# A change to a kernel

A Trainium2 kernel in raw Bass. Each change is traced through the code before it is run; then its result is given, and at the end why.

## The inputs

The reference program's inputs, by name, type and shape:

~~~text
x: float32 [4, 2048, 512]
ctx_1024: float32 [4, 77, 512]
mask_BxS2_bf0: bool [4, 77]
mask_BxS2_bk1: bool [4, 77]
g_xattn: float32 [2]
g_ffn: float32 [2]
L0_xattn_conv_w: float32 [4, 512, 512]
L0_xattn_conv_b: float32 [512]
L0_ffn_weight: float32 [512, 512]
L0_ffn_bias: float32 [512]
L1_xattn_U_w: float32 [512, 512]
L1_xattn_D_param: float32 [1, 512]
L1_ffn_Wr: float32 [512, 8]
L1_ffn_W1: float32 [8, 512, 2048]
L1_ffn_W2: float32 [8, 2048, 512]
~~~

## The kernel

This version passes the check below. Parts that the changes do not touch are left out, as marked.

~~~python
import math
from contextlib import ExitStack
import concourse.bass as bass
from concourse import mybir
F32 = mybir.dt.float32
F32R = mybir.dt.float32r
BF16 = mybir.dt.bfloat16
FP8 = mybir.dt.float8e4
I32 = mybir.dt.int32
U8 = mybir.dt.uint8
ALU = mybir.AluOpType
ACT = mybir.ActivationFunctionType
AX = mybir.AxisListType
P = 128
EPS = 1e-5
def ds(start, size):
    return bass.ds(start, size)
def flamingo_two_layers(nc, x, ctx, kmask, g_xattn, g_ffn, conv_w, conv_b, ffn_w, ffn_b, u_w, d_param,
                        wr, w1, w2, out):
    B, S, D = x.shape
    L = ctx.shape[1]
    E, _, F = w1.shape
    RATE = conv_w.shape[0]
    KB = D // P
    T = 4
    G = T * P
# ... lines 27 to 30 left out
    TC = (L - RATE) // RATE + 1
    CW = TC * RATE
    KEEP_A = HALF - TC
    BLK = 32
    NB = D // BLK
    CAP = int(1.25 * N / E)
    CT = CAP // P
    NC = E * CT
    CH = 2
# ... lines 40 to 42 left out
    MAXU = 2 * E
# ... lines 44 to 50 left out
    comp_d = nc.dram_tensor("comp_d", [B * TC, D], F32, kind="Internal").ap()
# ... lines 52 to 59 left out
    with top:
        def mem(stack):
            return lambda name, shape, dt: stack.enter_context(nc.sbuf_tensor(name, shape, dt))
        def sem(name):
            return top.enter_context(nc.semaphore(name))
# ... lines 65 to 70 left out
        bank = [top.enter_context(nc.psum_tensor(f"bank{i}", [P, 512], F32)) for i in range(8)]
# ... lines 72 to 80 left out
        def tb(name, shape, dt):
            size = math.prod(shape[1:]) * {F32: 4, F32R: 4, I32: 4, BF16: 2, FP8: 1}[dt]
            smalls_size[0] += -(-size // 32) * 32
            return tok.enter_context(nc.sbuf_tensor(name, shape, dt))
# ... lines 85 to 92 left out
        gbias = tb("gbias", [P, D], F32)
# ... lines 94 to 122 left out
        xs = tb("xs", [P, T, D], F32)
# ... lines 124 to 130 left out
        uw_hi = tb("uw_hi", [P, KB, D], F32R)
        uw_lo = tb("uw_lo", [P, KB, D], F32R)
        X = tb("X", [P, T * T, D], F32)
        LATE = NG - 2
        v_sd = sem("v_sd")
        s_xs, s_x, s_uq, s_cx, s_t, s_x3, s_y, s_slot = (sem("s_" + n) for n in ("xs", "x", "uq", "cx", "t", "x3", "y", "slot"))
        g_u, g_x1, g_xb, g_xd, g_y = (sem("g_" + n) for n in ("u", "x1", "xb", "xd", "y"))
        a_n1, a_bh, a_sq, a_ch, a_uh, a_st, a_al, a_th, a_tt, a_sd, a_re, a_mc, a_md, a_lt = (
            sem("a_" + n) for n in ("n1", "bh", "sq", "ch", "uh", "st", "al", "th", "tt", "sd", "re", "mc", "md", "lt"))
        p_bt, p_bm, p_ct, p_cu, p_cs, p_cr, p_ca, p_co, p_la, p_lb, p_dp, p_lt = (
            sem("p_" + n) for n in ("bt", "bm", "ct", "cu", "cs", "cr", "ca", "co", "la", "lb", "dp", "lt"))
# ... lines 142 to 146 left out
        LN = 2 * T + 1
# ... lines 148 to 159 left out
        def wait(eng, s, value):
            if isinstance(value, int) and value <= 0:
                assert value == 0
                return
            eng.wait_ge(s, value)
# ... lines 165 to 168 left out
        def groups(t):
            if not isinstance(t, int):
                return tuple(t - n if n else t for n in range(STAGES))
            return tuple(t - n if 0 <= t - n < NG else None for n in range(STAGES))
        def pipeline(eng, body, first, end=STEPS):
# ... lines 174 to 180 left out
        with setup:
            st = mem(setup)
            cw_b = st("cw_b", [P, RATE // 2, KB, D], F32)
            wf = st("wf", [P, KB, D], F32)
            uf = st("uf", [P, KB, D], F32)
            xc = st("xc", [CW, B, D], F32)
            us, umean, unm = st("us", [P, KB], F32), st("umean", [P, KB], F32), st("unm", [P, KB], F32)
            onesr = st("onesr", [P, P], F32R)
            wr_c = st("wr_c", [P, KB, E], F32)
            cwf = st("cwf", [L, B, E], F32)
            g_raw = st("g_raw", [P, 4], F32)
            fb_raw = st("fb_raw", [P, D], F32)
            cb_raw = st("cb_raw", [P, D], F32)
            dp = st("dp", [P, KB], F32)
            km = st("km", [L, B], U8)
# ... lines 196 to 201 stand in the diff
            comp = X[0:B * TC, 3 * T, :]
            xcT = X[:, 2 * T:3 * T - 1, :].rearrange("p t d -> p (t d)")[:, 0:KB * B * CW].rearrange("p (k c) -> p k c", k=KB)
            wq8 = X[:, 3 * T - 1, :].bitcast(FP8).rearrange("p (k d) -> p k d", k=KB)
            slot0 = st("slot0", [P, NC, 2], F32)
            wab = st("wab", [P, KB * NB], F32)
            wsc = st("wsc", [P, KB * NB], F32)
            win = st("win", [P, KB * NB], F32)
            xst = st("xst", [CW, B, 6], F32)
            xmv = st("xmv", [CW, B, 2], F32)
            xln = st("xln", [CW, B], F32)
            xrs = st("xrs", [CW, B], F32)
            cx = st("cx", [L, B, D], F32)
            cxT_hi = st("cxT_hi", [P, KB, B * L], F32R)
            cxT_lo = st("cxT_lo", [P, KB, B * L], F32R)
            uqf = X[:, 3 * T + 1:4 * T, :].rearrange("p t d -> p (t d)")[:, 0:KB * B * L].rearrange("p (k l) -> p k l", k=KB)
            cx_hl = st("cx_hl", [L, B, 2, D], F32R)
            uq_hl = st("uq_hl", [P, B, 2, KB, L], F32R)
            l_gate, l_bias, l_small, l_wf, l_uf, l_cx, l_xc, l_wr = (
                sem("l_" + n) for n in ("gate", "bias", "small", "wf", "uf", "cx", "xc", "wr"))
            l_cw = [sem(f"l_cw{r}") for r in range(RATE)]
            k_pool, k_gates, k_dve = sem("k_pool"), sem("k_gates"), sem("k_dve")
            k_wdq, k_cxlo = sem("k_wdq"), sem("k_cxlo")
            k_pe, k_act = sem("k_pe"), sem("k_act")
            w_init, w_comp, w_uq, w_cx = sem("w_init"), sem("w_comp"), sem("w_uq"), sem("w_cx")
            CXP = 6
# ... lines 227 to 244 stand in the diff
                       for n, at in enumerate(banks)}
            bank_of.update({"comp": 7, "keysum": 7, "wrsum": 7, "anyk": 7, "cwr": 5})
            POOL_STEPS = 14
            def cx_width(n):
                return (min(CXP * n + CXP, KB * B) - CXP * n) * L
            def cx_turned(t, n):
                return t[:, :, :].rearrange("p k c -> p (k c)")[:, CXP * n * L:CXP * n * L + cx_width(n)]
            wr_total = bank[bank_of["wrsum"]][:, 320:320 + E]
            any_total = bank[bank_of["anyk"]][:, 352:352 + B]
            cwr_bank = bank[bank_of["cwr"]][0:L, 384:384 + B * 2 * E].rearrange("l (b w) -> l b w", b=B)
        x2T_hi = tb("x2T_hi", [P, KB, G], F32R)
        x2T_lo = tb("x2T_lo", [P, KB, G], F32R)
        up_hi = tb("up_hi", [P, KB, G], F32R)
        up_lo = tb("up_lo", [P, KB, G], F32R)
# ... lines 259 to 265 left out
        uq = tb("uq", [P, 2, KB, L], F32R)
# ... lines 267 to 286 left out
        def scratch(n):
            at = taken[0]
# ... lines 289 to 296 left out
        before = scratch((E + 1) * E)
# ... lines 298 to 308 left out
        with exp:
# ... lines 310 to 345 left out
            u_T, u_ih, u_il, u_m1, u_h = (sem("u_" + n) for n in ("T", "ih", "il", "m1", "h"))
# ... lines 347 to 360 left out
            def expert_units(eng, e):
                begin = load(eng, unit_first[:, ds(e, 1)], MAXU)
                end = load(eng, unit_first[:, ds(e + 1, 1)], MAXU, 1)
# ... lines 364 to 381 left out
            def experts_on_gpsimd(pool, last_y):
# ... lines 383 to 397 left out
                def chunk_inputs(c):
                    at = load(pool, chunk_col[:, ds(c, 1)], NC - CH)
# ... lines 400 to 404 left out
                def unit_inputs(u):
                    at = load(pool, unit_col[:, ds(u, 1)], NC - 1)
# ... lines 407 to 410 left out
                def unit(u):
# ... lines 412 to 419 left out
                    at = load(pool, unit_col[:, ds(u, 1)], NC - 1)
# ... lines 421 to 425 left out
                def chunk(c):
# ... lines 427 to 435 left out
                    at = load(pool, chunk_col[:, ds(c, 1)], NC - CH)
# ... lines 437 to 456 left out
                with pool.Fori(0, E - 1) as e:
                    begin, end = expert_units(pool, e)
# ... lines 459 to 465 left out
                begin, end = expert_units(pool, E - 1)
# ... lines 467 to 484 left out
            def experts_on_scalar(act):
# ... lines 486 to 549 left out
                def experts():
# ... lines 551 to 561 left out
                    begin, end = expert_units(act, 0)
# ... lines 563 to 569 left out
                    with act.Fori(1, E - 1) as e:
                        begin, end = expert_units(act, e)
# ... lines 572 to 577 left out
                    begin, end = expert_units(act, E - 1)
# ... lines 579 to 584 left out
            def experts_on_tensor(pe):
# ... lines 586 to 598 left out
                def unit(e, u, c):
# ... lines 600 to 629 left out
                    opening = c is None
# ... lines 631 to 685 left out
                begin, end = expert_units(pe, 0)
# ... lines 687 to 695 left out
                with pe.Fori(1, E - 1) as e:
                    begin, end = expert_units(pe, e)
# ... lines 698 to 703 left out
                begin, end = expert_units(pe, E - 1)
# ... lines 705 to 709 left out
            def experts_on_vector(dve):
                def chunk_inputs(c):
                    for i in range(CH):
                        dve.wait_ge(e_ih, c * CH + i + 1)
                        dve.tensor_tensor(inT_lo[:, :, i * P:i * P + P], tbk[i][:, :].rearrange("p (k c) -> p k c", k=KB),
                                          inT_hi[:, :, i * P:i * P + P].bitcast(F32), ALU.subtract).then_inc(e_il, 1)
                def unit_inputs(u):
                    dve.wait_ge(u_ih, u + 1)
                    dve.tensor_tensor(uT_lo[:, :, :], unit_tb[:, :].rearrange("p (k c) -> p k c", k=KB),
                                      uT_hi[:, :, :].bitcast(F32), ALU.subtract).then_inc(u_il, 1)
                def split_w2(e, f):
                    dve.wait_ge(e_h2, e * FB + f + 1)
                    dve.tensor_tensor(w2_lo[:, f, :], w2_block(f), w2_hi[:, f, :].bitcast(F32),
                                      ALU.subtract).then_inc(e_split[f % RING], 1)
                LAG = BEHIND + 2
                def opening_chunk(u):
                    for i in range(CH):
                        dve.wait_ge(o_ih, u * CH + i + 1)
                        dve.tensor_tensor(inT_lo[:, :, i * P:i * P + P], acc[i][:, :].rearrange("p (k c) -> p k c", k=KB),
                                          inT_hi[:, :, i * P:i * P + P].bitcast(F32), ALU.subtract).then_inc(o_il, 1)
                def unit(u, opening=False):
                    def turned(q):
                        dve.wait_ge(u_hh, u * NF + q + 1)
                        dve.tensor_tensor(huT_lo[:, q % 2, :, :],
                                          turned_bank[q % 2][:, :].rearrange("p (f c) -> p f c", f=FQ),
                                          huT_hi[:, q % 2, :, :].bitcast(F32), ALU.subtract).then_inc(u_hl, 1)
# ... lines 736 to 745 left out
                    dve.scalar_tensor_tensor(out=obu[:, :], in0=unit_acc[:, :], scalar=gpu[:, 0:1], in1=xgu[:, :],
                                             op0=ALU.mult, op1=ALU.add).then_inc(u_out, 1)
# ... lines 748 to 766 left out
                def first_low(which, f):
                    fs = slice(f * P, f * P + P)
                    if which == 1:
                        dve.wait_ge(e_h1, f + 1)
                        dve.wait_ge(p_cs, NG)
                        dve.tensor_tensor(w1_lo[:, :, fs], w1_block(f), w1_hi[:, :, fs].bitcast(F32),
                                          ALU.subtract).then_inc(e_split[f % RING], 1)
# ... lines 774 to 780 left out
                def experts():
# ... lines 782 to 791 left out
                    begin, end = expert_units(dve, 0)
# ... lines 793 to 800 left out
                    with dve.Fori(1, E - 1) as e:
                        begin, end = expert_units(dve, e)
# ... lines 803 to 808 left out
                    begin, end = expert_units(dve, E - 1)
                    with dve.Fori(begin, end) as u:
# ... lines 811 to 817 left out
        @block.sync
        def _(sp):
            def rows(r0, n):
                return xf[ds(r0, n), :]
            def load_group(b, q):
# ... lines 823 to 839 stand in the diff
                    wait(sp, v_x3, T * (g - 3))
                    settled(sp)
                sp.dma_start(X[:, q * T:q * T + T, :], rows(r, G).rearrange("(j p) d -> p j d", p=P)).then_inc(s_x, 16)
            def load_keys(b):
                wait(sp, p_cs, NQ * b)
                settled(sp)
                sp.dma_start(uq[:, :, :, :].bitcast(F32).rearrange("p w k l -> p (w k l)"),
# ... lines 847 to 863 left out
            def load_taps(r):
                half_r = (cw_a, cw_b)[r // (RATE // 2)]
                sp.dma_start(half_r[:, r % (RATE // 2), :, :], cwv[r, :, :, :]).then_inc(l_cw[r], 16)
# ... lines 867 to 871 left out
            sp.dma_start(wf[:, :, :], ffn_w.rearrange("(k p) i -> p k i", p=P)).then_inc(l_wf, 16)
# ... lines 873 to 877 left out
            for l0, l1 in ((0, P // 2), (P // 2, L)):
                sp.dma_start(cx[l0:l1, :, :], ctx[:, l0:l1, :].rearrange("b l d -> l b d")).then_inc(l_cx, 16)
            with nc.allow_non_contiguous_dma(reason="small transposed loads"):
                sp.dma_start(dp[:, :], d_param.rearrange("o (k p) -> p (o k)", p=P)).then_inc(l_small, 16)
                sp.dma_start(km[:, :], kmask.rearrange("b l -> l b")).then_inc(l_small, 16)
            sp.dma_start(wr_sb[:, :, :], wr.rearrange("(k p) e -> p k e", p=P)).then_inc(l_wr, 16)
            sp.wait_ge(k_dve, dve_at["zero"])
# ... lines 885 to 889 left out
            sp.wait_ge(k_dve, dve_at["comp"])
            for r0, r1 in ((0, P // 2), (P // 2, B * TC)):
                sp.dma_start(comp_d[r0:r1, :], X[r0:r1, 3 * T, :]).then_inc(w_comp, 16)
# ... lines 893 to 896 left out
            sp.wait_ge(k_act, act_at[f"cxhi{B - 1}"])
            sp.dma_start(cx_d.rearrange("b l c -> l b c"),
                         cx_hl[:, :, :, :].bitcast(F32).rearrange("l b w d -> l b (w d)")).then_inc(w_cx, 16)
            sp.wait_ge(k_act, act_at[f"uqhi{KB - 1}"])
            sp.wait_ge(k_dve, dve_at[f"uqlo{KB - 1}"])
            sp.dma_start(uq_d.rearrange("b p c -> p b c"),
                         uq_hl[:, :, :, :, :].bitcast(F32).rearrange("p b w k l -> p b (w k l)")).then_inc(w_uq, 16)
# ... lines 904 to 921 left out
        def _(pool):
# ... lines 923 to 929 left out
            def y_of(g):
# ... lines 931 to 933 left out
                for j in range(T):
                    pool.tensor_scalar(y[:, j:j + 1, :], x3[:, ds((g % 2) * T + j, 1), :], y_sc[:, j:j + 1], y_nb[:, j:j + 1],
                                       ALU.mult, ALU.add).then_inc(g_y, 1)
            def body(z, a, b, c, d, e, beside=None):
                if a is not None:
                    r = (a % T) * T
                    wait(pool, s_x, 16 * (a + 1))
                    wait(pool, g_u, T * (a + 1))
                    settled(pool)
                    for j in range(T):
                        pool.tensor_tensor(X[:, ds(r + j, 1), :], X[:, ds(r + j, 1), :], xs[:, j:j + 1, :],
                                           ALU.add).then_inc(g_x1, 1)
                if beside is not None:
                    beside()
                if e is not None:
                    if e < NG - 1:
                        y_of(e)
                    scatter_slots(e)
                if a is not None:
                    wait(pool, v_q, T * (a + 1))
                    settled(pool)
                    for j in range(T):
                        pool.tensor_tensor(n1[:, j, :].rearrange("p (n c) -> p n c", c=BLK),
                                           q8[:, j, :].rearrange("p (n c) -> p n c", c=BLK),
                                           s64[:, j, :].unsqueeze(2).to_broadcast([P, NB, BLK]),
                                           ALU.mult).then_inc(g_xd, 1)
                    wait(pool, a_n1, T * (a + 1))
                    wait(pool, g_x1, T * (a + 1))
                    settled(pool)
                    for j in range(T):
                        pool.tensor_tensor(X[:, ds(r + j, 1), :], X[:, ds(r + j, 1), :],
                                           gbias[:, :].unsqueeze(1), ALU.add).then_inc(g_xb, 1)
                if z is not None:
                    wait(pool, v_ln["a"], (LN + 2) * (z + 1))
                    settled(pool)
                    for j in range(T):
                        pool.tensor_scalar(xs[:, j, :], xs[:, j, :], a_sc[:, j:j + 1], ln["a"][3][:, j:j + 1],
                                           ALU.mult, ALU.add).then_inc(g_u, 1)
# ... lines 972 to 1024 left out
        def _(act):
# ... lines 1026 to 1032 left out
            def normed(kind, dst, src, s):
                for j in range(T):
                    act.activation(dst[:, j, :], src(j), ACT.Identity, bias=ln[kind][3][:, j:j + 1],
                                   scale=ln[kind][2][:, j:j + 1]).then_inc(s, 1)
            def squares(x, g, total, nm, sq, s, added, told, spare):
                wait(act, added, T * (g + 1))
                act.activation(nm[:, :], total[:, :], ACT.Copy, scale=-1.0 / D).then_inc(told, 1)
# ... lines 1040 to 1045 left out
            def rstd_of_squares(kind, g, sq, s, rs):
                wait(act, s, T * (g + 1))
                act.activation(lv[kind][:, :], sq[:, :], ACT.Ln, bias=eps[:, :], scale=1.0 / D).then_inc(a_rs[kind], 1)
                wait(act, a_rs[kind], 2 * g + 1)
                settled(act)
                act.activation(rs, lv[kind][:, :], ACT.Exp, scale=-0.5).then_inc(a_rs[kind], 1)
            def rstd_late(g):
# ... lines 1053 to 1055 left out
                act.activation(rs_d[:, :], lv["d"][:, :], ACT.Exp, scale=-0.5).then_inc(a_rs["d"], 1)
            def late(g):
                return isinstance(g, int) and g >= LATE
            def body(z, a, b, c, d, e, beside=(None, None)):
# ... lines 1060 to 1064 left out
                def up(h):
# ... lines 1066 to 1070 left out
                    act.activation(up_hi[:, h, :], u_banks[h % 2][:, :], ACT.Relu).then_inc(a_uh, 1)
                def quantised_hi(j):
# ... lines 1073 to 1077 left out
                    act.activation(xdT_hi[:, :, j * P:j * P + P],
                                   q_banks[j % 2][:, :].rearrange("p (k i) -> p k i", k=KB), ACT.Copy).then_inc(a_bh, 1)
                def second_hi(j):
# ... lines 1081 to 1086 left out
                    act.activation(x2T_hi[:, :, j * P:j * P + P],
                                   x_banks[j][:, :].rearrange("p (k i) -> p k i", k=KB), ACT.Copy).then_inc(a_ch, 1)
# ... lines 1089 to 1091 left out
                if d is not None:
                    wait(act, v_sm, 3 * d + 2)
                    settled(act)
                    for j in range(T):
                        act.activation(al[:, j, :], p_sc[:, j, :], ACT.Exp, bias=nbx[:, j:j + 1],
                                       scale=rs_c[:, ds((d % T) * T + j, 1)], accum_out=ssm[:, j:j + 1]).then_inc(a_al, 1)
                if final(d):
                    chances()
                if d is not None:
# ... lines 1101 to 1103 left out
                    act.activation(alT_hi[:, :], b_s[0:L, :], ACT.Copy).then_inc(a_th, 1)
# ... lines 1105 to 1111 left out
                if e is not None:
# ... lines 1113 to 1115 left out
                    for j in range(T):
                        act.activation(tt[:, j, :], x3[:, ds(xe + j, 1), :], ACT.Identity, bias=nb_d[:, j:j + 1],
                                       scale=rs_d[:, j:j + 1]).then_inc(a_tt, 1)
                    wait(act, a_tt, T * (e + 1))
                    act.dma_start(t_d[ds(er, G), :].rearrange("(j p) e -> p j e", p=P), tt[:, :, :]).then_inc(s_t, 16)
# ... lines 1121 to 1129 left out
                if e is not None:
                    wait(act, g_y, T * (e + 1))
                    act.dma_start(of[ds(er, G), :].rearrange("(j p) e -> p j e", p=P), y[:, :, :]).then_inc(s_y, 16)
# ... lines 1133 to 1141 left out
                if b is not None:
                    rstd_of_squares("c", b, sq_c, a_sq, rs_c[:, ds((b % T) * T, T)])
                if c is not None:
                    wait(act, p_lt, c + 1)
                    wait(act, p_la, c)
                    act.activation(lT[:, :], p_lT, ACT.Copy).then_inc(a_lt, 1)
# ... lines 1148 to 1154 stand in the diff
                    rstd("a", z)
                up(3)
                quantised_hi(2)
                quantised_hi(3)
                if beside[1] is not None:
                    beside[1]()
                if z is not None and opening:
# ... lines 1162 to 1164 left out
                if c is not None:
                    wait(act, p_cs, c + 1)
                    wait(act, p_cr, c)
                    act.activation(sT[:, :], b_s[0:L, :], ACT.Identity, bias=maskb[:, ds(c, 1)]).then_inc(a_st, 1)
# ... lines 1169 to 1182 left out
            act.wait_ge(k_dve, dve_at[f"xmv{B - 1}"])
            act.activation(xln[:, :], xmv[:, :, 1], ACT.Ln, bias=eps[0:CW, :]).then_inc(k_act, 1)
            act.wait_ge(k_act, act_at["xln"])
            act.activation(xrs[:, :], xln[:, :], ACT.Exp, scale=-0.5).then_inc(k_act, 1)
            body(*groups(0))
            act.wait_ge(ready, 1)
            act.activation(onesr[:, :], onesf[:, :], ACT.Copy).then_inc(k_act, 1)
            act.wait_ge(l_uf, 16)
            for k in range(KB):
                act.activation(uf[:, k, :], uf[:, k, :], ACT.Copy, accum_out=us[:, k:k + 1]).then_inc(k_act, 1)
            act.wait_ge(k_act, act_at[f"us{KB - 1}"])
            act.activation(unm[:, :], us[:, :], ACT.Copy, scale=-1.0 / D).then_inc(k_act, 1)
            act.activation(umean[:, :], us[:, :], ACT.Copy, scale=1.0 / D).then_inc(k_act, 1)
            act.wait_ge(k_act, act_at["unm"])
            def centred_and_linear():
                for k in range(KB):
                    act.wait_ge(k_pe, pe_at[f"wd{k}"])
                    act.activation(wd_hi[:, k, :], bank[bank_of[f"wd{k}"]][:, :], ACT.Copy).then_inc(k_act, 1)
                for k in range(KB):
                    act.activation(uf[:, k, :], uf[:, k, :], ACT.Identity, bias=unm[:, k:k + 1]).then_inc(k_act, 1)
                act.wait_ge(k_pe, pe_at["comp"])
            def projection_high():
                for k in range(KB):
                    act.wait_ge(k_pe, pe_at[f"uw{k}"])
                    act.activation(uw_hi[:, k, :], bank[bank_of[f"uw{k}"]][:, :], ACT.Copy).then_inc(k_act, 1)
            body(*groups(1), beside=(centred_and_linear, projection_high))
            for n in range(CXN):
                act.wait_ge(k_pe, pe_at[f"cxT{n}"])
                act.activation(cx_turned(cxT_hi, n), bank[bank_of[f"cxT{n}"]][:, 0:cx_width(n)], ACT.Copy).then_inc(k_act, 1)
# ... lines 1212 to 1222 stand in the diff
            body(*groups(3))
            act.wait_ge(k_dve, dve_at["cwf"])
            act.activation(cwr[:, :, 0:E], cwf[:, :, :], ACT.Copy).then_inc(k_act, 1)
            pipeline(act, body, 4)
            experts()
        @block.tensor
        def _(pe):
# ... lines 1230 to 1239 left out
            def body(z, a, b, c, d, e, beside=None):
# ... lines 1241 to 1271 left out
                def logits(k):
                    if k == 0 and b is not None:
                        wait(pe, v_x2, T * b + 3)
                    if k == 0 and c == 0:
                        wait(pe, k_dve, dve_at["wrlo"])
# ... lines 1277 to 1308 left out
                def turn_second(j):
# ... lines 1310 to 1312 left out
                    if j == 0 and isinstance(b, int) and b < 2:
                        wait(pe, k_dve, dve_at[("uqf3", "cwf")[b]])
# ... lines 1315 to 1382 left out
                if c is not None:
# ... lines 1384 to 1387 left out
                    product(b_s[0:L, :], [term for h in range(KB) for term in
                                          split_terms(uq[:, 0, h, :], uq[:, 1, h, :], up_hi[:, h, :], up_lo[:, h, :])]
                            ).then_inc(p_cs, 1)
            def transposes(step, pieces):
                for dst, src in pieces:
                    last = pe.transpose(bank[bank_of[step]][:, dst], src, ident[0:src.shape[0], 0:src.shape[0]])
                last.then_inc(k_pe, 1)
            pe.wait_ge(k_pool, POOL_STEPS)
            pe.wait_ge(ready, 1)
            pe.wait_ge(k_dve, dve_at[f"xn{B - 1}"])
            for k in range(KB):
                if k >= 2:
                    pe.wait_ge(k_dve, dve_at[f"xcT{k - 2}"])
# ... lines 1401 to 1416 stand in the diff
                    pe.wait_ge(k_dve, dve_at["comp"])
                transposes(f"uw{k}", [(slice(h * P, h * P + P), uf[:, h, k * P:k * P + P]) for h in range(KB)])
            pe.wait_ge(k_dve, dve_at["wd1"])
            body(*groups(1))
            pe.wait_ge(l_cx, 32)
            for n in range(CXN):
                pe.wait_ge(k_dve, dve_at[("wd2", "wd3", "uw0")[n]])
                transposes(f"cxT{n}", [(slice((i - CXP * n) * L, (i - CXP * n) * L + L), cx[:, i % B, i // B * P:i // B * P + P])
                                       for i in range(CXP * n, min(CXP * n + CXP, KB * B))])
            def keys():
                pe.wait_ge(k_act, act_at["onesr"])
                pe.wait_ge(k_dve, dve_at[f"cxT{CXN - 1}"])
                for k in range(KB):
                    for c in (cxT_hi, cxT_lo):
                        last = pe.matmul(bank[bank_of["keysum"]][:, 0:B * L], onesr[:, :], c[:, k, :],
                                         start=(k == 0 and c is cxT_hi), stop=(k == KB - 1 and c is cxT_lo))
                last.then_inc(k_pe, 1)
# ... lines 1434 to 1437 left out
                last.then_inc(k_pe, 1)
                pe.matmul(any_total, onesf[0:L, :], kfree[:, :], start=True, stop=True, skip_group_check=True).then_inc(k_pe, 1)
                for h in range(KB):
# ... lines 1441 to 1445 left out
                    last.then_inc(k_pe, 1)
            def context_logits():
# ... lines 1448 to 1453 left out
                last.then_inc(k_pe, 1)
            body(*groups(2), beside=keys)
            body(*groups(3), beside=context_logits)
            pe.wait_ge(k_dve, dve_at["cwlo"])
# ... lines 1458 to 1463 left out
            pe.matmul(bank[0][:, 0:E], onesc, counts[:, :], start=True, stop=True).then_inc(c_tot, 1)
            experts_on_tensor(pe)
        @block.vector
        def _(dve):
# ... lines 1468 to 1481 left out
            def shift(kind, g):
# ... lines 1483 to 1486 left out
            def slots_of(g):
                wait(dve, v_pp, 7 * g + 2)
                dve.tensor_scalar(over[:, :], pos[:, :], float(CAP), float(1 << 20), ALU.is_gt, ALU.mult).then_inc(v_pp, 1)
                dve.tensor_scalar(posi[:, :], pos[:, :], -1.0, None, ALU.add).then_inc(v_pp, 1)
                dve.scalar_tensor_tensor(out=fl1[:, :], in0=rwm[:, :], scalar=-float(CT * P), in1=pos[:, :],
                                         op0=ALU.mult, op1=ALU.add).then_inc(v_pp, 1)
                wait(dve, v_pp, 7 * g + 5)
                dve.scalar_tensor_tensor(out=fl2[:, :], in0=fl1[:, :], scalar=1.0 / P, in1=over[:, :],
                                         op0=ALU.mult, op1=ALU.add).then_inc(v_pp, 1)
                dve.tensor_scalar(posm[:, :], posi[:, :], P - 1, None, ALU.bitwise_and).then_inc(v_pp, 1)
                wait(dve, v_pp, 7 * g + 7)
                dve.scalar_tensor_tensor(out=fl1[:, :], in0=posm[:, :], scalar=NC - 1.0 / P, in1=fl2[:, :],
                                         op0=ALU.mult, op1=ALU.add).then_inc(v_fl, 1)
# ... lines 1500 to 1502 left out
                wait(dve, v_tok, g)
                dve.tensor_scalar(pay[:, :, 1], rp[:, :], gates[:, 3:4], None, ALU.mult).then_inc(v_pay, 1)
                dve.tensor_copy(pay[:, :, 0].bitcast(I32), tokid[:, :]).then_inc(v_pay, 1)
                dve.tensor_scalar(flat[:, :], fl1[:, :], float(E * CT) - 1.0 / P, None, ALU.add).then_inc(v_flat, 1)
                wait(dve, v_pay, 2 * g + 2)
# ... lines 1508 to 1514 stand in the diff
                    return X[:, ds((g % T) * T + j, 1), :]
                def add_linear(j):
                    if b is None:
                        return
                    wait(dve, g_xb, T * b + j + 1)
                    if j == 0:
                        wait(dve, a_mc, b)
                    wait(dve, p_bm, T * b + j + 1)
                    xb = tile_of(b, j).rearrange("p o d -> p (o d)")
                    dve.scalar_tensor_tensor(out=xb, in0=l_banks[j % 2][:, :], scalar=gates[:, 2:3], in1=xb,
                                             op0=ALU.mult, op1=ALU.add, accum_out=sum_c[:, j:j + 1]).then_inc(v_x2, 1)
                def add_attention(j):
                    if d is None:
                        return
                    if j == 0:
                        wait(dve, v_scf, d + 1)
                        wait(dve, a_md, min(d, LATE) if isinstance(d, int) else d)
# ... lines 1532 to 1536 left out
                    dve.scalar_tensor_tensor(out=x3[:, ds((d % 2) * T + j, 1), :].rearrange("p o d -> p (o d)"),
                                             in0=o_banks[j % 2][:, :], scalar=scf[:, j:j + 1], in1=xb,
                                             op0=ALU.mult, op1=ALU.add, accum_out=sum_d[:, j:j + 1]).then_inc(v_x3, 1)
                def positions():
# ... lines 1541 to 1545 left out
                    dve.tensor_reduce(pos[:, :], rpe[:, :, :], AX.X, ALU.add).then_inc(v_pp, 1)
# ... lines 1547 to 1552 left out
                def scale_of_y():
# ... lines 1554 to 1563 left out
                    dve.tensor_scalar(y_sc[:, :], rs_d[:, :], gates[:, 3:4], 1.0, ALU.mult, ALU.add).then_inc(v_ys, 1)
                    wait(dve, v_ys, 3 * e + 1)
                    dve.tensor_scalar(y_nb[:, :], nb_d[:, :], gates[:, 3:4], None, ALU.mult).then_inc(v_ys, 1)
                def routed():
# ... lines 1568 to 1570 left out
                    dve.tensor_reduce(rsum[:, :], re_[:, :, :], AX.X, ALU.add).then_inc(v_re, 1)
# ... lines 1572 to 1585 left out
                def up_rest(h):
# ... lines 1587 to 1591 left out
                    dve.scalar_tensor_tensor(out=up_lo[:, h, :], in0=u_banks[h % 2][:, :], scalar=0.0,
                                             in1=up_hi[:, h, :].bitcast(F32), op0=ALU.max, op1=ALU.subtract
                                             ).then_inc(v_ul, 1)
                def turned_rest(banks, hi, lo, g, j, ready_hi, s):
                    if g is None:
                        return
                    wait(dve, ready_hi, T * g + j + 1)
                    dve.tensor_tensor(lo[:, :, j * P:j * P + P], banks[j % len(banks)][:, :].rearrange("p (k i) -> p k i", k=KB),
                                      hi[:, :, j * P:j * P + P].bitcast(F32), ALU.subtract).then_inc(s, 1)
# ... lines 1601 to 1607 stand in the diff
                        return
                    _, mv, rs, nb = ln["a"]
                    s, at = v_ln["a"], (LN + 2) * z + 2 * T
                    rz = (z % T) * T
                    wait(dve, a_rs["a"], 2 * (z + 1))
                    settled(dve)
# ... lines 1614 to 1616 left out
                    wait(dve, s, at + 1)
                    dve.tensor_tensor(a_sc[:, :], a_m[:, :], ng[:, ds(rz, T)], ALU.add).then_inc(s, 1)
# ... lines 1619 to 1627 left out
                                             op0=ALU.mult, op1=ALU.mult).then_inc(v_sm, 1)
                if final(c):
                    positions()
                if final(d):
                    scaled_logits()
                    scale_of_y()
# ... lines 1634 to 1642 stand in the diff
                    scaled_logits()
                if d is not None:
                    wait(dve, a_th, d + 1)
                    dve.tensor_tensor(alT_lo[:, :], b_s[0:L, :], alT_hi[:, :].bitcast(F32), ALU.subtract).then_inc(v_tl, 1)
                    wait(dve, a_al, T * (d + 1))
                    dve.reciprocal(srd[:, :], ssm[:, :]).then_inc(v_sm, 1)
# ... lines 1649 to 1654 left out
                add_linear(2)
# ... lines 1656 to 1688 left out
                up_rest(1)
                add_attention(3)
                late_stats(3)
                if final(d):
                    late_means()
                    dve.memset(onesc, 1.0).then_inc(c_one, 1)
# ... lines 1695 to 1703 stand in the diff
                turned_rest(q_banks, xdT_hi, xdT_lo, a, 1, a_bh, v_bl)
                up_rest(2)
                if not opening:
                    first_scale()
# ... lines 1708 to 1713 stand in the diff
                for j in range(T):
                    turned_rest(x_banks, x2T_hi, x2T_lo, b, j, a_ch, v_cl)
                if d is not None:
                    wait(dve, p_lb, d + 1)
                    if c is not None:
                        wait(dve, p_la, c + 1)
# ... lines 1720 to 1722 left out
                    dve.tensor_reduce(lg[:, :, :], lq[:, :, :, :].rearrange("p j w e -> p j e w"), AX.X,
                                      ALU.add).then_inc(v_r, 1)
# ... lines 1725 to 1729 left out
                if d is not None:
# ... lines 1731 to 1733 left out
                    dve.tensor_tensor(rd[:, :, :], lg[:, :, :], per_expert(rmx), ALU.subtract).then_inc(v_r, 1)
# ... lines 1735 to 1745 left out
                    dve.tensor_reduce(ohs[:, :], oh[:, :, :].rearrange("p j e -> p e j"), AX.X, ALU.add).then_inc(v_r, 1)
                    wait(dve, v_r, 7 * d + 7)
                    wait(dve, v_oh, 3 * d + 2)
                    dve.tensor_tensor(counts[:, :], counts[:, :], ohs[:, :], ALU.add).then_inc(v_oh, 1)
# ... lines 1750 to 1754 left out
            def step(name, instruction):
                instruction.then_inc(k_dve, 1)
                done[0] += 1
                assert dve_at[name] == done[0], name
            def after(name):
                dve.wait_ge(k_dve, dve_at[name])
            def low_part(name, lo, hi):
                dve.wait_ge(k_act, act_at[name])
                step(name, dve.tensor_tensor(lo, bank[bank_of[name]][:, 0:lo.shape[1]], hi.bitcast(F32), ALU.subtract))
# ... lines 1764 to 1770 left out
            dve.wait_ge(k_act, act_at["xrs"])
# ... lines 1772 to 1780 left out
            for k in range(KB):
                dve.wait_ge(k_pe, pe_at[f"xcT{k}"])
# ... lines 1783 to 1785 left out
            wblocks = wf[:, :, :].rearrange("p k (n c) -> p (k n) c", c=BLK)
            step("wab", dve.tensor_reduce(wab[:, :], wblocks, AX.X, ALU.max, apply_absolute_value=True))
            after("wab")
            step("wsc", dve.tensor_scalar(wsc[:, :], wab[:, :], 64 / 7.5, 64e-30, ALU.mult, ALU.max))
            after("wsc")
            step("win", dve.reciprocal(win[:, :], wsc[:, :]))
            after("win")
            bc = lambda a: a[:, :].unsqueeze(2).to_broadcast([P, KB * NB, BLK])
            q8w = wq8[:, :, :].rearrange("p k (n c) -> p (k n) c", c=BLK)
            step("wq8", dve.tensor_tensor(q8w, wblocks, bc(win), ALU.mult, saturate=False))
            def compressed_and_linear():
                dve.wait_ge(l_bias, 32)
                step("gbias", dve.tensor_scalar(gbias[:, :], fb_raw[:, :], gates[:, 2:3], None, ALU.mult))
                dve.wait_ge(k_pe, pe_at["comp"])
# ... lines 1800 to 1831 stand in the diff
            after("anyk")
            step("anyi", dve.reciprocal(anyi[:, :], anyk[:, :]))
            after("anyi")
            step("anyr", dve.tensor_tensor(anyr[:, :], anyk[:, :], anyi[:, :], ALU.mult))
            after("anyr")
            step("gx", dve.tensor_scalar(gx[:, :].rearrange("p (b q) -> p b q", b=B),
                                         anyr[:, :].unsqueeze(2).to_broadcast([P, B, NQ]), gates[:, 1:2], None, ALU.mult))
            step("kbias", dve.scalar_tensor_tensor(out=kmf[:, :], in0=kmf[:, :], scalar=-1e30, in1=anyr[0:L, :],
                                                   op0=ALU.mult, op1=ALU.mult))
            after("kbias")
            step("maskb", dve.tensor_copy(maskb[:, :].rearrange("l (b q) -> l b q", b=B),
                                          kmf[:, :].unsqueeze(2).to_broadcast([L, B, NQ])))
# ... lines 1844 to 1850 stand in the diff
            n = [0]
            def chain(instruction):
                instruction.then_inc(c_v, 1)
                n[0] += 1
                dve.wait_ge(c_v, n[0])
            dve.wait_ge(c_tot, 1)
            by = lambda v, n: v.rearrange("o (a b) -> o a b", b=n)
            chain(dve.tensor_copy(tot, bank[0][0:1, 0:E]))
# ... lines 1859 to 1862 left out
            chain(dve.tensor_reduce(odd, tiles_over[:, :, 0:KT - 1:2], AX.X, ALU.add))
            chain(dve.tensor_reduce(even, tiles_over[:, :, 1:KT - 1:2], AX.X, ALU.add))
# ... lines 1865 to 1931 left out
~~~

## The check

Each version is built for the chip and then run in the instruction-level simulator with its race detector on. The run must end, and the outputs must be finite and agree with the reference within bounds. A version can fail by a data race, a semaphore race, a deadlock, NaN or inf, wrong values, a read of memory that it has not written, or a refusal by the build. The simulator fills memory that was never written with NaN and refuses most reads of bytes that still belong to an earlier tile.

## Change 1, to the kernel above

~~~diff
--- before.py
+++ after.py
@@ -196,6 +196,7 @@
             kmf = st("kmf", [L, B], F32)
             kfree = st("kfree", [L, B], F32)
             onesf = st("onesf", [P, P], F32)
+            keysum = st("keysum", [P, B * L], F32)
             anyk = st("anyk", [P, B], F32)
             anyi = st("anyi", [P, B], F32)
             anyr = st("anyr", [P, B], F32)
@@ -227,18 +228,18 @@
             CXN = -(-KB * B // CXP)
             DVE_STEPS = ["zero", *[f"xst{b}" for b in range(B)], *[f"xmv{b}" for b in range(B)],
                          *[f"xn{b}" for b in range(B)], "nmask", "ng", "mg", *[f"xcT{k}" for k in range(KB)],
-                         "wab", "wsc", "win", "wq8", "gbias", "comp", *[f"wd{k}" for k in range(KB)], "kmf", "kfree",
-                         *[f"uw{k}" for k in range(KB)], *[f"cxT{n}" for n in range(CXN)],
-                         *[f"uq{w}{k}" for k in range(KB) for w in "maf"], "wrc", *[f"uqlo{k}" for k in range(KB)],
+                         "wab", "wsc", "win", "wq8", "gbias", "comp", *[f"wd{k}" for k in range(KB)], "uw0", "kmf", "kfree",
+                         *[f"uw{k}" for k in range(1, KB)], *[f"cxT{n}" for n in range(CXN)],
+                         *[f"uqf{k}" for k in range(KB)], "wrc", *[f"uqlo{k}" for k in range(KB)],
                          "wrlo", "anyk", "anyi", "anyr", "gx", "kbias", "maskb", "cwf", "cwlo"]
             dve_at = {n: i + 1 for i, n in enumerate(DVE_STEPS)}
-            PE_STEPS = [*[f"xcT{k}" for k in range(KB)], *[f"wd{k}" for k in range(KB)], "comp",
+            PE_STEPS = [*[f"xcT{k}" for k in range(KB)], "comp", *[f"wd{k}" for k in range(KB)],
                         *[f"uw{k}" for k in range(KB)], *[f"cxT{n}" for n in range(CXN)],
                         "keysum", "wrsum", "anyk", *[f"uq{k}" for k in range(KB)], "cwr"]
             pe_at = {n: i + 1 for i, n in enumerate(PE_STEPS)}
             ACT_STEPS = ["xln", "xrs", "onesr", *[f"us{k}" for k in range(KB)], "unm", "umean", *[f"wd{k}" for k in range(KB)],
                          *[f"uc{k}" for k in range(KB)], *[f"uw{k}" for k in range(KB)], *[f"cxT{n}" for n in range(CXN)],
-                         *[f"cxhi{b}" for b in range(B)], *[f"uqhi{k}" for k in range(KB)], "wrhi", "cwhi"]
+                         *[f"cxhi{b}" for b in range(B)], "keysum", *[f"uqr{k}" for k in range(KB)], *[f"uqhi{k}" for k in range(KB)], "wrhi", "cwhi"]
             act_at = {n: i + 1 for i, n in enumerate(ACT_STEPS)}
             bank_of = {f"{name}{n}": at for name, banks in
                        (("xcT", (1, 2, 1, 2)), ("wd", (1, 2, 6, 0)), ("uw", (3, 4, 5, 7)), ("cxT", (6, 0, 3)), ("uq", (4, 5, 6, 0)))
@@ -823,17 +824,19 @@
                 g = b * NQ + q
                 r = b * S + q * G
                 shift = TC if q < 2 else L
-                wait(sp, s_xs, 48 * g)
+                wait(sp, s_xs, 80 * g)
                 settled(sp)
                 wait(sp, g_x1, T * g)
                 settled(sp)
                 sp.dma_start(xs[:, 0:T - 1, :],
                              rows(r + shift, G - P).rearrange("(j p) d -> p j d", p=P)).then_inc(s_xs, 16)
                 m = {1: KEEP_A - (HALF - P), 3: (S - L) - (S - P)}.get(q, P // 2)
-                sp.dma_start(xs[0:m, T - 1, :], rows(r + shift + G - P, m)).then_inc(s_xs, 16)
-                rest = {1: comp_d[ds(b * TC, TC), :], 3: ctx.rearrange("b l d -> (b l) d")[ds(b * L, L), :]}
-                sp.dma_start(xs[m:P, T - 1, :],
-                             rest.get(q, None) if q in rest else rows(r + shift + G - P + m, P - m)).then_inc(s_xs, 16)
+                m0, m1 = m // 16 * 16 - 16 * (m % 16 == 0), m + (P - m) // 16 * 16 - 16 * ((P - m) % 16 == 0)
+                last_rows = lambda at, n: rows(r + shift + G - P + at, n)
+                rest = {1: lambda at, n: comp_d[ds(b * TC + at - m, n), :],
+                        3: lambda at, n: ctx.rearrange("b l d -> (b l) d")[ds(b * L + at - m, n), :]}.get(q, last_rows)
+                for at, end, source in ((0, m0, last_rows), (m0, m, last_rows), (m, m1, rest), (m1, P, rest)):
+                    sp.dma_start(xs[at:end, T - 1, :], source(at, end - at)).then_inc(s_xs, 16)
                 wait(sp, s_x, 16 * g)
                 settled(sp)
                 if not isinstance(g, int) or g >= T:
@@ -1148,7 +1151,7 @@
                 up(2)
                 if beside[0] is not None:
                     beside[0]()
-                opening = isinstance(a, int) and a == 0
+                opening = isinstance(a, int) and a < 2
                 quantised_hi(0)
                 quantised_hi(1)
                 if z is not None and not opening:
@@ -1212,11 +1215,19 @@
             act.wait_ge(l_cx, 32)
             for b in range(B):
                 act.activation(cx_hl[:, b, 0, :], cx[:, b, :], ACT.Copy).then_inc(k_act, 1)
-            body(*groups(2))
+            def key_sums():
+                act.wait_ge(k_pe, pe_at["anyk"])
+                act.activation(keysum[:, :], bank[bank_of["keysum"]][:, 0:B * L], ACT.Copy).then_inc(k_act, 1)
+            def keys_of_context():
+                for k in range(KB):
+                    act.wait_ge(k_dve, dve_at[f"uqf{k}"])
+                    act.activation(uqf[:, k, :], uqf[:, k, :], ACT.Relu).then_inc(k_act, 1)
+            body(*groups(2), beside=(key_sums, keys_of_context))
+            act.wait_ge(k_act, act_at[f"uqr{KB - 1}"])
+            act.wait_ge(l_small, 32)
             for k in range(KB):
-                act.wait_ge(k_dve, dve_at[f"uqf{k}"])
                 act.activation(uq_hl[:, :, 0, k, :], uqf[:, k, :].rearrange("p (b l) -> p b l", b=B),
-                               ACT.Copy).then_inc(k_act, 1)
+                               ACT.Identity, scale=dp[:, k:k + 1]).then_inc(k_act, 1)
             act.wait_ge(k_dve, dve_at["wrc"])
             act.activation(wr_hl[:, :, 0:E], wr_c[:, :, :], ACT.Copy).then_inc(k_act, 1)
             act.wait_ge(w_init, 48)
@@ -1401,16 +1412,15 @@
                 transposes(f"xcT{k}", [(slice(b * CW, b * CW + CW), xc[:, b, k * P:k * P + P]) for b in range(B)])
             pe.wait_ge(k_dve, dve_at["xcT3"])
             for r in range(RATE):
-                if r == RATE - 1:
-                    pe.wait_ge(k_wdq, KB)
-                    for k in range(KB):
-                        transposes(f"wd{k}", [(slice(n * P, n * P + P), wf[:, n, k * P:k * P + P]) for n in range(KB)])
                 pe.wait_ge(l_cw[r], 16)
                 half_r = (cw_a, cw_b)[r // (RATE // 2)]
                 for k in range(KB):
                     last = pe.matmul(bank[7][0:B * TC, :], xcT[:, k, r:B * CW:RATE], half_r[:, r % (RATE // 2), k, :],
                                      start=(r == 0 and k == 0), stop=(r == RATE - 1 and k == KB - 1))
             last.then_inc(k_pe, 1)
+            pe.wait_ge(k_wdq, KB)
+            for k in range(KB):
+                transposes(f"wd{k}", [(slice(n * P, n * P + P), wf[:, n, k * P:k * P + P]) for n in range(KB)])
             pe.wait_ge(k_act, act_at[f"uc{KB - 1}"])
             for k in range(KB):
                 if k == KB - 1:
@@ -1508,7 +1518,7 @@
                 dve.tensor_scalar(tokid[:, :], tokid[:, :], float(G), None, ALU.add).then_inc(v_tok, 1)
             def late(g):
                 return isinstance(g, int) and g >= LATE
-            def body(z, a, b, c, d, e, beside=None):
+            def body(z, a, b, c, d, e, beside=(None, None)):
                 per_expert = lambda v, n=E: v[:, :].unsqueeze(2).to_broadcast([P, T, n])
                 parts_at = lambda at: lq[:, :, at:at + 2, :].rearrange("p j w e -> p j (w e)")
                 def tile_of(g, j):
@@ -1601,7 +1611,7 @@
                 def first_moments():
                     if z is None:
                         return
-                    wait(dve, s_xs, 48 * (z + 1))
+                    wait(dve, s_xs, 80 * (z + 1))
                     moments("a", z, lambda j: xs[:, j, :])
                 def first_scale():
                     if z is None:
@@ -1634,9 +1644,13 @@
                     positions()
                     routed()
                 add_linear(0)
+                filling = isinstance(b, int) and b == 0
+                if filling:
+                    add_linear(1)
                 if a is not None:
                     moments("b", a, lambda j: tile_of(a, j), g_x1)
-                add_linear(1)
+                if not filling:
+                    add_linear(1)
                 if a is not None:
                     shift("b", a)
                 if not final(d):
@@ -1695,9 +1709,9 @@
                 if final(c):
                     for f in range(2):
                         low(2, f)
-                if beside is not None:
-                    beside()
-                opening = isinstance(a, int) and a == 0
+                if beside[0] is not None:
+                    beside[0]()
+                opening = isinstance(a, int) and a < 2
                 if not opening:
                     first_moments()
                 turned_rest(q_banks, xdT_hi, xdT_lo, a, 0, a_bh, v_bl)
@@ -1708,6 +1722,8 @@
                 up_rest(3)
                 turned_rest(q_banks, xdT_hi, xdT_lo, a, 2, a_bh, v_bl)
                 turned_rest(q_banks, xdT_hi, xdT_lo, a, 3, a_bh, v_bl)
+                if beside[1] is not None:
+                    beside[1]()
                 if opening:
                     first_moments()
                     first_scale()
@@ -1800,32 +1816,34 @@
                 step("comp", dve.tensor_tensor(comp, bank[7][0:B * TC, :], cb_raw[0:B * TC, :], ALU.add))
                 for k in range(KB):
                     low_part(f"wd{k}", wd_lo[:, k, :], wd_hi[:, k, :])
-            body(*groups(1), beside=compressed_and_linear)
+            def first_projection():
+                low_part("uw0", uw_lo[:, 0, :], uw_hi[:, 0, :])
+            body(*groups(1), beside=(compressed_and_linear, first_projection))
             dve.wait_ge(l_small, 32)
             step("kmf", dve.tensor_copy(kmf[:, :], km[:, :]))
             after("kmf")
             step("kfree", dve.tensor_scalar(kfree[:, :], kmf[:, :], -1.0, 1.0, ALU.mult, ALU.add))
-            for k in range(KB):
+            for k in range(1, KB):
                 low_part(f"uw{k}", uw_lo[:, k, :], uw_hi[:, k, :])
             for n in range(CXN):
                 low_part(f"cxT{n}", cx_turned(cxT_lo, n), cx_turned(cxT_hi, n))
             def keys():
                 for h in range(KB):
                     dve.wait_ge(k_pe, pe_at[f"uq{h}"])
-                    step(f"uqm{h}", dve.tensor_scalar(uqf[:, h, :], bank[bank_of["keysum"]][:, 0:B * L], umean[:, h:h + 1],
-                                                      None, ALU.mult))
-                    after(f"uqm{h}")
-                    step(f"uqa{h}", dve.tensor_tensor(uqf[:, h, :], bank[bank_of[f"uq{h}"]][:, 0:B * L], uqf[:, h, :], ALU.add))
-                    after(f"uqa{h}")
-                    step(f"uqf{h}", dve.tensor_scalar(uqf[:, h, :], uqf[:, h, :], 0.0, dp[:, h:h + 1], ALU.max, ALU.mult))
+                    if h == 0:
+                        dve.wait_ge(k_act, act_at["keysum"])
+                    step(f"uqf{h}", dve.scalar_tensor_tensor(out=uqf[:, h, :], in0=keysum[:, :], scalar=umean[:, h:h + 1],
+                                                             in1=bank[bank_of[f"uq{h}"]][:, 0:B * L],
+                                                             op0=ALU.mult, op1=ALU.add))
                 step("wrc", dve.scalar_tensor_tensor(out=wr_c[:, :, :], in0=wr_total.unsqueeze(1).to_broadcast([P, KB, E]),
                                                      scalar=-1.0 / D, in1=wr_sb[:, :, :], op0=ALU.mult, op1=ALU.add))
-            body(*groups(2), beside=keys)
+            body(*groups(2), beside=(keys, None))
             for h in range(KB):
                 dve.wait_ge(k_act, act_at[f"uqhi{h}"])
-                step(f"uqlo{h}", dve.tensor_tensor(uq_hl[:, :, 1, h, :],
-                                                   uqf[:, h, :].rearrange("p (b l) -> p b l", b=B),
-                                                   uq_hl[:, :, 0, h, :].bitcast(F32), ALU.subtract))
+                step(f"uqlo{h}", dve.scalar_tensor_tensor(out=uq_hl[:, :, 1, h, :],
+                                                          in0=uqf[:, h, :].rearrange("p (b l) -> p b l", b=B),
+                                                          scalar=dp[:, h:h + 1], in1=uq_hl[:, :, 0, h, :].bitcast(F32),
+                                                          op0=ALU.mult, op1=ALU.subtract))
             dve.wait_ge(k_act, act_at["wrhi"])
             step("wrlo", dve.tensor_tensor(wr_hl[:, :, E:2 * E], wr_c[:, :, :], wr_hl[:, :, 0:E].bitcast(F32), ALU.subtract))
             step("anyk", dve.tensor_scalar(anyk[:, :], any_total, 1.0, None, ALU.min))
@@ -1844,7 +1862,7 @@
             def context_logits():
                 dve.wait_ge(k_pe, pe_at["cwr"])
                 step("cwf", dve.tensor_reduce(cwf[:, :, :], cwr_bank.rearrange("l b (w e) -> l b e w", w=2), AX.X, ALU.add))
-            body(*groups(3), beside=context_logits)
+            body(*groups(3), beside=(context_logits, None))
             dve.wait_ge(k_act, act_at["cwhi"])
             step("cwlo", dve.tensor_tensor(cwr[:, :, E:2 * E], cwf[:, :, :], cwr[:, :, 0:E].bitcast(F32), ALU.subtract))
             pipeline(dve, body, 4)
~~~

### Trace

1. The diff, hunk by hunk.
- Setup gains SBUF `keysum` [P, B*L] F32.
- `DVE_STEPS` moves "uw0" before "kmf" and drops the uqm and uqa steps. `PE_STEPS` puts "comp" before wd. `ACT_STEPS` gains "keysum" and uqr0..3.
- SP `load_group` sends the last xs tile in four DMAs instead of two, and `s_xs` counts 80 per group.
- ACT and DVE: `opening` becomes `a < 2`.
- ACT: `key_sums` and `keys_of_context` join body(2), and uqhi becomes a scale by `dp`.
- PE: the wd transposes (banks 1, 2, 6, 0) move behind all taps of comp (bank 7).
- DVE: `beside` becomes a pair, and `add_linear(1)` comes earlier when b == 0.
- DVE: the uw0 low part enters body(1), uqf is one instruction, and uqlo multiplies by `dp`.

2. Counter lists against code.
- DVE code runs gbias, comp, wd0..3, then uw0 in body(1). After it come kmf, kfree, uw1..3, cxT0..2, uqf0..3, wrc, uqlo0..3 and wrlo. The list matches, so the assertion in `step` holds.
- ACT code runs the cxT copies, cxhi, keysum, uqr0..3, uqhi0..3, wrhi, cwhi. That matches.
- PE code runs xcT, comp, wd, uw, cxT, which also matches.

3. DMA split. The shapes fit B=4, L=80, RATE=4: CXN is 3 for 16 blocks, and `wrsum` begins at column 320. TC is then 20.
- q=1: m = 128-20 = 108, m0 = 96, m1 = 108+16 = 124. Pieces are 0-96, 96-108, 108-124, 124-128. comp_d rows are b*20+0..16 and +16..20, which is exact.
- q=3: m = 48, m0 = 48-16 = 32, m1 = 48+80-16 = 112. Pieces are 0-32, 32-48, 48-112, 112-128, and the ctx rows cover 0..80.
- q=0 and q=2: m = 64, m0 = 48, m1 = 112.
- No piece is empty. With the first DMA that makes five, so 5*16 = 80. SP waits `80 * g` before issuing and DVE waits `80 * (z + 1)`, so only one group is in flight and the full count means all has landed. Whether an unprinted line waits on `s_xs` cannot be seen.

4. PE order. wd0 writes bank 1 after `pe.wait_ge(k_dve, dve_at["xcT3"])`, so xcT reads of banks 1 and 2 are over. Comp accumulates in bank 7 alone. uw3 on bank 7 still follows `pe.wait_ge(k_dve, dve_at["comp"])`. ACT's closing wait on `pe_at["comp"]` is now weaker, but ACT has already waited for wd3, which counts past comp.

5. Does a finished comp no longer prove something it used to? Formerly the last tap followed `pe.wait_ge(k_wdq, KB)`, so comp implied that wq8 (X tile 11) had been dequantised. SP loads group 2 into X tiles 8..11.
- `load_group` for g=2 waits `g_x1` >= 8.
- Pool gives those for a=1 after `g_u` >= 8, and z=1's g_u needs `v_ln["a"]` from DVE's first_moments and first_scale in body(1).
- With a=0 these stand after `beside[0]`, whose low_part("wd3") needs ACT wd3, PE wd3 and k_wdq = 4.
- The chain reaches SP, so wq8 is free. xcT (tiles 8..10) is covered too, since comp precedes wd.

6. uw0 in body(1). DVE waits `act_at["uw0"]` after its four turned_rest calls. ACT issues uw0 in `projection_high` after its four quantised_hi calls, needing only PE's uw steps, which precede PE body(1). ACT's rstd for z=1 comes later and DVE's first_moments follows beside[1], so there is no cycle. cxT2 into bank 3 waits for "uw0" in k_dve, now met earlier but after the same read.

7. keysum in body(2). ACT waits `pe_at["anyk"]`, so keysum, wrsum and anyk have all been written to bank 7. The later uq products use 4, 5, 6, 0. The Trainium skill's PSUM page says two engines reading one bank and quadrant at once collide. DVE's wr_total read of bank 7 comes after uqf0, which waited `k_act` at "keysum". The any_total read comes later still. No overlap.

8. Can ACT blocking in `key_sums` deadlock with PE? PE's place for keys() is unprinted. DVE already blocks on uq3 before turned_rest(0), so PE cannot need v_bl of a=1 before keys(). Reusing a q bank needs the low read as well as the high one. turn_second(0) with b=0 waits "uqf3", so it cannot come earlier. keys() itself waits "onesr" and cxT2, both before body(2). ACT's beside[1] waits for uqf, which DVE issues in its beside[0]. The loop is open.

9. `opening` at a=1 now occurs with b=0. DVE does moments z=2 before the x_banks low parts, and ACT does rstd z=2 after quantised_hi(3). If ACT's second_hi comes before rstd, it needs PE transposes released by v_x2 and uqf3, both earlier on DVE. If it comes after, DVE has already issued first_moments. Either order progresses. Pool waits for v_ln only at the end of its body, after its a=1 work.

10. `add_linear(1)` before the moments at b=0. It waits g_xb >= 2, given by Pool in body(1), and p_bm >= 2. Bank l_banks[1] has no earlier user in body(2). The PE product needs group 0's transposed data from step 1. Whether PE places something dependent on the a=1 moments before that product lies in omitted lines. The quantised input of a=1 is the only plausible dependent, and steady-state add_linear(0) shows that the products begin before it. v_x2 order is 0, 1, 2, 3 as before.

11. Arithmetic. uqf is keysum*umean + uq, then Relu, then *dp, equal to the old max and multiply. hi is the rounded scaled value, and lo is uqf*dp - hi. DVE's in0 is SBUF and in1 is PSUM, so only one tensor input is in PSUM. ACT reads uqf after `uqr3`. DVE uqlo waits uqhi{h}, past every in-place Relu write. ACT's dp read follows `l_small` 32, both DMAs. uqf in X tiles 13..15 is used until uqlo, and the uq_d store waits on it; SP's later load of group 3 is unprinted.

12. Setup memory is reused by x2T, up and the tensors after them. dp is now read after body(2), yet kmf, 64 bytes or so away, is also read there. keysum adds 1280 bytes and shifts later setup tensors. The total cannot be formed from the printed lines, and this is the remaining risk together with the hidden overlays.

13. Weighing. No printed line gives a fault. The riskiest new access is ACT's read of bank 7 beside DVE's, closed by `dve.wait_ge(k_act, act_at["keysum"])`. The lost k_wdq implication is closed through `g_x1`. A pass is expected, with some doubt left for unprinted PE order and space.

Verdict before the run: it passes the check (chance of passing: 80 in 100).

### Result

The version passed the check.

## Why change 1 passed

A near version failed with a data race:

~~~text
PsumBankConflict: PSUM bank conflict (core 0): Activation READ(bank7) and the earlier PE WRITE(bank7) both use PSUM bank 7, partitions 0-31, and nothing orders them: the earlier instruction is PE instruction #157 and engine Activation is only synchronized with PE instructions through #152.
Prior Instruction I-4421 :  PE Matmult out=[dt.float32@bank7_set+352:[[512, 128], [1, 4]]] in=[dt.float32@kfree_set:[[4, 77], [1, 4]], dt.float32@onesf_set:[[128, 77], [1, 128]]] start_tensor_calc=True stop_tensor_calc=True tile_size=(128, 128) tile_position=(0, 0)  update:S[k_pe]++1
[cut]
~~~

From that version to this one:

~~~diff
--- before.py
+++ after.py
@@ -1217,5 +1217,5 @@
                 act.activation(cx_hl[:, b, 0, :], cx[:, b, :], ACT.Copy).then_inc(k_act, 1)
             def key_sums():
-                act.wait_ge(k_pe, pe_at["keysum"])
+                act.wait_ge(k_pe, pe_at["anyk"])
                 act.activation(keysum[:, :], bank[bank_of["keysum"]][:, 0:B * L], ACT.Copy).then_inc(k_act, 1)
             def keys_of_context():
~~~

The delicate place is bank 7 in body(2). Before this change the DVE alone read the key sums, after waiting for `uq{h}`, a later PE step. Now ACT reads them in `key_sums`, while PE still has other work in the same bank: the "wrsum" matmuls at column 320 and the "anyk" matmul at column 352. `act.wait_ge(k_pe, pe_at["anyk"])` keeps the read behind all three. The uq products that follow use banks 4, 5, 6 and 0.

The near version waited only for `pe_at["keysum"]`. Its message fits: ACT was synchronised through PE instruction #152, and #157 is the write at `bank7_set+352` from `kfree` and `onesf`, the "anyk" matmul. The columns differ, but the bank and partitions 0-31 are shared. The deciding rule is the skill's PSUM page: two engines must not access one bank and quadrant at once, disjoint columns included. The message applies the same rule.

On the other side, `dve.wait_ge(k_act, act_at["keysum"])` before `uqf0` puts the DVE's later reads of `wr_total` and `any_total` behind ACT's read. No chip run is shown.

The trace in hindsight. The forecast was right. Step 7 decided it, naming both waits that order bank 7. The message gives L as 77 and B as 4, so step 3's "L=80" is false, and with it its row counts (the comp_d rows end at b*19+19, the ctx rows at 77) and three numbers. Step 3: "TC is then 20"; 77 // 4 is 19, so for q=1 m is 109 and the pieces are 0-96, 96-109, 109-125, 125-128. Step 3: "q=3: m = 48"; it is 51, with pieces 0-48, 48-51, 51-115, 115-128. Step 12: "keysum adds 1280 bytes"; 4 * 77 * 4 is 1232. The pieces stay non-empty and exact, so the conclusion stands. Step 10 rested on left-out PE lines and on a guess from `add_linear(0)`; steps 8, 9 and 12 also leaned on unprinted lines. The pass settles their doubts for the simulator.

To carry over. When a read of a PSUM bank moves to another engine, check that its wait covers every matmul into that bank and quadrant that is not itself held behind the read, not only the one whose result is read, and that the next engine to use the bank waits for the new read.
